# A change to a kernel

A Trainium2 kernel in Tile for eight cores. Each change is traced through the code before it is run; then its result is given, and at the end why.

## The inputs

From the reference program:

~~~python
kernel_name = 'mk_flamingo_gated_d2_seqx_r4_8155ad'
~~~

The reference program's inputs, by name, type and shape, before any split over the cores:

~~~text
x: bfloat16 [8, 256, 256]
ctx_1024: bfloat16 [8, 256, 256]
g_xattn: bfloat16 [2]
g_ffn: bfloat16 [2]
L0_xattn_Wq: bfloat16 [256, 256]
L0_xattn_bq: bfloat16 [256]
L0_xattn_Wk: bfloat16 [256, 256]
L0_xattn_bk: bfloat16 [256]
L0_xattn_Wv: bfloat16 [256, 256]
L0_xattn_bv: bfloat16 [256]
L0_xattn_Wo: bfloat16 [256, 256]
L0_xattn_bo: bfloat16 [256]
L0_ffn_norm_scale: bfloat16 [256]
L0_ffn_w_router: bfloat16 [8, 256]
L0_ffn_w_up: bfloat16 [8, 1024, 256]
L0_ffn_w_down: bfloat16 [8, 256, 512]
L1_xattn_Wq: bfloat16 [256, 1024]
L1_xattn_Wkv: bfloat16 [256, 2048]
L1_xattn_Wo: bfloat16 [1024, 256]
L1_xattn_bo: bfloat16 [256]
L1_ffn_wi: bfloat16 [1024, 256]
L1_ffn_bi: bfloat16 [1024]
L1_ffn_wo: bfloat16 [256, 1024]
L1_ffn_bo: bfloat16 [256]
L1_ffn_lora_A: bfloat16 [8, 16, 256]
L1_ffn_lora_B: bfloat16 [8, 1024, 16]
L1_ffn_gate_w: bfloat16 [8, 256]
L1_ffn_gate_b: bfloat16 [8]
~~~

## The kernel

This version passes the check below.

~~~python
import concourse.tile as tile
from concourse import mybir
from concourse.masks import make_identity
BF = mybir.dt.bfloat16
F32 = mybir.dt.float32
I32 = mybir.dt.int32
AF = mybir.ActivationFunctionType
ALU = mybir.AluOpType
AX = mybir.AxisListType
LOW, HIGH = 1e-25, 1e25
CORES = ("core_a", "core_b", "hbm")
ALL = [list(range(8))]
ORDER = """
w6 n10* msk* vq* Kmm* z10* T10* V0p* n11* c10* Kact* Ke0* q00* gates* w1 S00* z11* T11* V0e* c11* vT* q01* V1p*
cb* S10* V1e* xp0* o00* S11* e00* w1 wr1* p10* wr2* p20* w1 p30* xp1* w2 p40* o01* p50* silu* A0g* e01* r10* p11*
A0u* r20* p21* r50* kk0* kk1* p31* r30* A0h* A1m* p41* r51* kk2* p51* r40* A0d* kk3* B0m* A1h* A0a* A1d* r11*
B0h* r21* A1a* B1m* r31* kv0* r41* B0d* B1h* B0a* kv1* A2m* B1d* B1a* kv2* A2h* A3m* kv3* small* A3h* A2d* A2a*
B2m* B2h* A3d* A3a* B3m* B3h* B2d* B2a* A4m* A4h* B3d* B3a* A5m* A5h* A4d* A4a* lb2* A6m* A6h* A5d* A5a* A7m*
ffn* A6d* A6a* exp* A7h* B4m* A7d* A7a* a.stats3* B4h* a.z3* B5m* B4d* B4a* a.t3* B5h* a.q* B5d* a.s0* B5a* B6m*
a.s1* B6h* a.av0* a.s2* B6d* B6a* a.av1* a.to0* B7m* B7h* a.s3* a.av2* B7d* a.av3* a.ok* w2 B7a* a.to1* w1 b.stats3*
a.wo* w3 b.z3* b.t3* w2 b.q* a.stats4* b.s0* b.s1* w2 a.z4* a.t4* a.route* a.low* b.av0* b.s2* a.base0* b.av1*
b.s3* b.to0* a.mask* a.lora0* a.weigh* b.av2* a.base1* b.av3* b.ok* b.to1* a.lora1* w1 b.wo* b.stats4* a.fin* w4 b.z4*
b.t4* b.route* b.low* b.base0* b.mask* b.base1* b.lora0* b.lora1* b.weigh* b.fin*
"""
def input_shard_spec():
    return {"x": (CORES, None, None), "ctx_1024": (CORES, None, None)}
def kernel(tc, ins, outs):
    nc = tc.nc
    ins = {k: a[:] for k, a in ins.items()}
    out = outs[0][:]
    with tc.block(schedule_with_timeline_sim=True):
        with tc.sbuf_pool(name="sb", bufs=1) as sb, tc.sbuf_pool(name="wk", bufs=3) as wk, \
                tc.psum_pool(name="ps", bufs=1) as ps:
            _body(tc, nc, ins, out, sb, wk, ps)
def _body(tc, nc, ins, out, sb, wk, ps):
    def T(shape, dt, name):
        return sb.tile(shape, dt, name=name)
    def W(shape, dt, name, bufs=3):
        r = wk.tile(shape, dt, name=name, tag=name, bufs=bufs)
        print("TILE", name, bufs, nc.next_id(), flush=True)
        return r
    def P(tag, shape, dt=F32):
        r = ps.tile(shape, dt, name=tag, tag=tag, bufs=5 if tag == "mi" else 1)
        print("TILE", tag, 5 if tag == "mi" else 1, nc.next_id(), flush=True)
        return r
    AB = ("a", "b")
    mm = nc.tensor.matmul
    v = nc.vector
    gp = nc.gpsimd
    act = nc.scalar.activation
    SL = [slice(0, 128), slice(128, 256)]
    def load_w(name, k, f, eng):
        w = T([128, k, f], BF, "w_" + name)
        eng.dma_start(out=w[:], in_=ins[name].rearrange("(k p) f -> p k f", p=128))
        return w
    def row(dst, name, f, eng):
        src = ins[name]
        if len(src.shape) == 1:
            src = src.rearrange("(o f) -> o f", f=f)
        eng.dma_start(out=dst, in_=src)
    def bcast(name, n, eng):
        t = T([128, n], BF, "bc_" + name)
        eng.dma_start(out=t[:], in_=ins[name].partition_broadcast(128))
        return t
    x = T([128, 2, 256], BF, "x")
    nc.scalar.dma_start(out=x[:], in_=ins["x"][0].rearrange("(t p) f -> p t f", p=128))
    ctxT = T([128, 2, 256], BF, "ctxT")
    nc.sync.dma_start_transpose(out=ctxT[:], in_=ins["ctx_1024"][0])
    vqr = T([2, 256], BF, "vq")
    row(vqr[0:1, :], "L0_xattn_bq", 256, nc.scalar)
    row(vqr[1:2, :], "L0_xattn_bk", 256, nc.scalar)
    wk0 = load_w("L0_xattn_Wk", 2, 256, gp)
    wq0 = load_w("L0_xattn_Wq", 2, 256, nc.sync)
    wv0 = load_w("L0_xattn_Wv", 2, 256, nc.sync)
    bo0 = bcast("L0_xattn_bo", 256, nc.scalar)
    nc.scalar.preload_act_table_set("exp_and_others")
    ident = T([128, 128], BF, "ident")
    make_identity(nc, ident[:])
    ones = T([128, 128], BF, "ones")
    v.memset(ones[:], 1.0)
    wide = T([128, 512], BF, "wide")
    v.memset(wide[:], 0.0)
    va = T([16, 256], BF, "va")
    vb = T([16, 256], BF, "vb")
    v.memset(va[:], 0.0)
    v.memset(vb[:], 0.0)
    v0 = T([128, 2, 16, 17], BF, "v0")
    v.memset(v0[:, :, :, 16:17], 1.0)
    v1 = T([128, 2, 16, 65], BF, "v1")
    v.memset(v1[:, :, :, 64:65], 1.0)
    mhalf = T([128, 1], F32, "mhalf")
    v.memset(mhalf[:], -0.5)
    gv = T([128, 4], BF, "gv")
    gp.dma_start(out=gv[:, 0:2], in_=ins["g_xattn"].partition_broadcast(128))
    gp.dma_start(out=gv[:, 2:4], in_=ins["g_ffn"].partition_broadcast(128))
    wo0 = load_w("L0_xattn_Wo", 2, 256, gp)
    iota8 = T([128, 8], F32, "iota8")
    gp.iota(iota8[:], pattern=[[1, 8]], base=0, channel_multiplier=0, allow_small_or_imprecise_dtypes=True)
    def tie_1(w):
        ab = W([128, 2, 8], BF, "ab8", 2)
        v.scalar_tensor_tensor(ab[:], w, -1.0, w, ALU.mult, ALU.max)
        return ab
    def tie_2(ab, nm):
        pa = P("w", [128, 2, 8])
        mm(pa[:], ones[:], ab[:], start=True, stop=True)
        yield
        mx = W([128, 1], F32, "mx8", 2)
        v.tensor_reduce(out=mx[:], in_=pa[:], axis=AX.XY, op=ALU.max)
        yield
        tb = T([128, 8], F32, nm)
        v.tensor_scalar(tb[:], iota8[:], mx[:], -(2.0 ** -24), ALU.mult, ALU.mult)
        return tb
    wup, wdn = {}, {}
    def load_experts(e, n):
        a = T([128, 2, n * 1024], BF, f"wup{e}")
        nc.sync.dma_start_transpose(out=a[:], in_=ins["L0_ffn_w_up"][e:e + n].rearrange("e f d -> (e f) d"))
        b = T([128, 4, n * 256], BF, f"wdn{e}")
        nc.sync.dma_start_transpose(out=b[:], in_=ins["L0_ffn_w_down"][e:e + n].rearrange("e f d -> (e f) d"))
        for i in range(n):
            wup[e + i] = a[:, :, i * 1024:(i + 1) * 1024]
            wdn[e + i] = b[:, :, i * 256:(i + 1) * 256]
    row(va[0:1, :], "L0_xattn_bv", 256, nc.sync)
    row(va[1:2, :], "L0_ffn_norm_scale", 256, nc.sync)
    row(va[2:10, :], "L0_ffn_w_router", 256, nc.sync)
    row(vb[0:8, :], "L1_ffn_gate_w", 256, nc.sync)
    gb = bcast("L1_ffn_gate_b", 8, nc.sync)
    wkv = T([128, 2, 2048], BF, "wkv")
    nc.sync.dma_start(out=wkv[:], in_=ins["L1_xattn_Wkv"].rearrange("(k p) f -> p k f", p=128))
    load_experts(0, 1)
    load_experts(1, 1)
    load_experts(2, 2)
    load_experts(4, 2)
    load_experts(6, 2)
    wq1 = load_w("L1_xattn_Wq", 2, 1024, nc.sync)
    wo1 = load_w("L1_xattn_Wo", 8, 256, nc.sync)
    bo1 = bcast("L1_xattn_bo", 256, nc.sync)
    lb = T([128, 8, 8, 16], BF, "lb")
    nc.sync.dma_start(out=lb[:], in_=ins["L1_ffn_lora_B"].rearrange("e (p i) r -> p e i r", i=8))
    aT = T([128, 2, 128], BF, "aT")
    nc.sync.dma_start_transpose(out=aT[:], in_=ins["L1_ffn_lora_A"].rearrange("e r d -> (e r) d"))
    woT = T([128, 8, 256], BF, "woT")
    nc.sync.dma_start_transpose(out=woT[:], in_=ins["L1_ffn_wo"])
    wiT = T([128, 2, 1024], BF, "wiT")
    nc.sync.dma_start_transpose(out=wiT[:], in_=ins["L1_ffn_wi"])
    bo2 = bcast("L1_ffn_bo", 256, nc.sync)
    bi8 = T([8, 128], BF, "bi8")
    nc.sync.dma_start(out=bi8[:], in_=ins["L1_ffn_bi"].rearrange("(c f) -> c f", f=128))
    def stats(src, nm):
        st = W([128, 6], F32, "st", 4)
        mv = W([128, 2], F32, "mv" + nm, 2)
        v.bn_stats(out=st[:], in_=src)
        yield
        v.bn_aggr(out=mv[:], in_=st[:])
        yield
        return mv
    def rsqrt(dst, var, eps, nm):
        ve = W([128, 1], F32, "ve" + nm, 2)
        v.tensor_scalar(ve[:], var, eps, None, ALU.add)
        gp.tensor_tensor(dst, ve[:], mhalf[:], ALU.pow)
    def rstd_of(mv, nm):
        r = W([128, 1], F32, "r" + nm, 2)
        rsqrt(r[:], mv[:, 1:2], 1e-5, nm)
        return r
    def transpose2(src, tag, dst_name, eng="v"):
        pt = P(tag, [128, 2, 128], BF)
        for k in range(2):
            nc.tensor.transpose(pt[:, k, :], src[:, k * 128:(k + 1) * 128], ident[:])
        yield
        dst = W([128, 2, 128], BF, dst_name, 2)
        if eng == "v":
            v.tensor_copy(dst[:], pt[:])
        else:
            act(out=dst[:], in_=pt[:], func=AF.Copy)
        return dst
    D = {}
    S = {}
    inv = [T([128, 32], F32, f"inv{i}") for i in range(2)]
    def step(f):
        S[f.__name__] = f
        return f
    def per_half(f):
        for s_ in range(2):
            S[f"{f.__name__}{s_}"] = lambda s_=s_: f(s_)
        return f
    def columns(src, n, name, tag):
        pt = P(tag, [128, 2, n], BF)
        for k in range(2):
            nc.tensor.transpose(pt[:, k, :], src[:, k * 128:(k + 1) * 128], ident[0:n, 0:n])
        yield
        c = T([128, 2, n], F32, name)
        v.tensor_copy(c[:], pt[:])
        return c
    def warm(n):
        wp = P("w", [128, 512])
        for _ in range(n):
            mm(wp[:], ones[:], wide[:], start=True, stop=True)
    @per_half
    def n1(s):
        D["mv1", s] = mv = yield from stats(x[:, s, :], "1")
        D["r1", s] = rstd_of(mv, "1")
    msk_ = T([128, 2], F32, "msk")
    kb = T([128, 2, 2], F32, "kb")
    kT = [[T([128, 256], BF, f"kT{k}{b}") for b in range(2)] for k in range(2)]
    @step
    def msk():
        v.tensor_reduce(out=msk_[:, 0:1], in_=ident[:].rearrange("p (j r) -> p j r", r=32)[:, :, 0:16], axis=AX.XY, op=ALU.add)
        v.tensor_scalar(msk_[:, 1:2], msk_[:, 0:1], -1.0, 1.0, ALU.mult, ALU.add)
    vqT = {}
    @step
    def vq():
        vqT[0] = c = yield from columns(vqr, 2, "vqT", "b")
        yield
        for k in range(2):
            v.tensor_scalar(kb[:, k, :], msk_[:], c[:, k, 1:2], None, ALU.mult)
    def kmm(k):
        D["pk", k] = pk = P("mi", [128, 256])
        for c in range(2):
            mm(pk[:], wk0[:, c, k * 128:(k + 1) * 128], ctxT[:, c, :], start=c == 0, stop=c == 1)
    @step
    def Kmm():
        kmm(0)
        yield
        kmm(1)
    @step
    def Ke0():
        v.tensor_scalar(kT[0][0][:], D["pk", 0][:], msk_[:, 0:1], kb[:, 0, 0:1], ALU.mult, ALU.add)
    @step
    def Kact():
        for k, b in ((0, 1), (1, 1), (1, 0)):
            act(out=kT[k][b][:], in_=D["pk", k][:], func=AF.Identity, scale=msk_[:, b:b + 1], bias=kb[:, k, b:b + 1])
            yield
    @per_half
    def z1(s):
        D["z1", s] = z = W([128, 256], BF, "z1", 2)
        v.tensor_scalar(z[:], x[:, s, :], D["mv1", s][:, 0:1], D["r1", s][:], ALU.subtract, ALU.mult)
    @per_half
    def T1(s):
        D["t1", s] = pt = P(AB[s], [128, 2, 128], BF)
        for k in range(2):
            nc.tensor.transpose(pt[:, k, :], D["z1", s][:, k * 128:(k + 1) * 128], ident[:])
    @per_half
    def c1(s):
        D["zT", s] = z = W([128, 2, 128], BF, "zT1", 2)
        v.tensor_copy(z[:], D["t1", s][:])
    @per_half
    def q0(s):
        pq = P(AB[s], [128, 2, 128])
        for k in range(2):
            for c in range(2):
                mm(pq[:, k, :], wq0[:, c, k * 128:(k + 1) * 128], D["zT", s][:, c, :], start=c == 0, stop=c == 1)
        yield
        D["q", s] = q = W([128, 2, 128], BF, "qT0", 2)
        v.tensor_tensor(q[:], pq[:], vqT[0][:, :, 0:1].to_broadcast([128, 2, 128]), ALU.add)
    def vproj(t):
        D["pv", t] = pv = P("a" if t else "mi", [128, 256])
        for c in range(2):
            mm(pv[:], ctxT[:, c, SL[t]], wv0[:, c, :], start=c == 0, stop=c == 1)
    def vevac(t):
        v.tensor_copy(v0[:, t, :, 0:16], D["pv", t][:].rearrange("p (h r) -> p h r", r=16))
    for t_ in range(2):
        S[f"V{t_}p"] = lambda t_=t_: vproj(t_)
        S[f"V{t_}e"] = lambda t_=t_: vevac(t_)
    def scores(s, kt):
        tiles = [P("mi", [128, 4, 128]) for _ in range(4)]
        for g in range(4):
            for j in range(4):
                sl = slice(32 * j, 32 * j + 32)
                mm(tiles[j][:, g, :], kT[g // 2][g % 2][sl, SL[kt]], D["q", s][sl, g // 2, :], start=True, stop=True)
        for j in range(4):
            yield
            D["P", s, kt, j] = p = W([128, 4, 128], BF, "P0", 12)
            act(out=p[:], in_=tiles[j][:], func=AF.Exp, scale=0.25)
            if kt == s:
                gp.memset(p[64:128, :, 0:64], 0.0)
    S["S00"] = lambda: scores(0, 0)
    S["S10"] = lambda: scores(1, 0)
    S["S11"] = lambda: scores(1, 1)
    @per_half
    def o0(s):
        o = P(AB[s], [128, 16, 17])
        for j in range(4):
            for g in range(4):
                h = (g // 2) * 8 + 2 * j + g % 2
                for kt in range(s + 1):
                    mm(o[:, h, :], D["P", s, kt, j][:, g, :], v0[:, kt, h, :], start=kt == 0, stop=kt == s)
        D["o", s] = o
    @per_half
    def e0(s):
        o = D["o", s]
        rl = inv[s][:, 0:16]
        v.reciprocal(rl, o[:, :, 16])
        yield
        D["on", s] = on = W([128, 16, 16], BF, "on0")
        v.tensor_tensor(on[:], o[:, :, 0:16], rl.unsqueeze(2).to_broadcast([128, 16, 16]), ALU.mult)
    tg = T([128, 4], F32, "tg")
    TX0, TX1, TF0, TF1 = (tg[:, i:i + 1] for i in range(4))
    qtr = T([128, 2], F32, "qtr")
    cbt = T([128, 256], F32, "cb")
    xp = T([128, 2, 256], F32, "xp")
    xnT, wu, acc = [None, None], [None, None], [None, None]
    vTc = {}
    @step
    def gates():
        act(out=tg[:], in_=gv[:], func=AF.Tanh)
    @step
    def vT():
        vTc[0] = c = yield from columns(va, 16, "vT", "a")
        yield
        v.tensor_scalar(c[:, :, 1:2], c[:, :, 1:2], (1 + 1e-6) ** -0.5, None, ALU.mult)
        v.tensor_scalar(qtr[:, 0:1], TF0, 0.5, None, ALU.mult)
        v.tensor_scalar(qtr[:, 1:2], TF0, -0.5, None, ALU.mult)
    @step
    def cb():
        bvb = T([128, 2], BF, "bvb")
        v.tensor_copy(bvb[:], vTc[0][:, :, 0])
        yield
        pp = P("b", [128, 256])
        for k in range(2):
            mm(pp[:], bvb[:, k:k + 1].to_broadcast([128, 128]), wo0[:, k, :], start=k == 0, stop=k == 1)
        yield
        v.tensor_tensor(cbt[:], pp[:], bo0[:], ALU.add)
    def xpre(s):
        v.scalar_tensor_tensor(xp[:, s, :], cbt[:], TX0, x[:, s, :], ALU.mult, ALU.add)
    S["xp0"], S["xp1"] = (lambda: xpre(0)), (lambda: xpre(1))
    @per_half
    def p1(s):
        D["oT", s] = yield from transpose2(D["on", s][:].rearrange("p h r -> p (h r)"), AB[s], "oT0")
    @per_half
    def p2(s):
        pp = P(AB[s], [128, 256])
        for k in range(2):
            mm(pp[:], D["oT", s][:, k, :], wo0[:, k, :], start=k == 0, stop=k == 1)
        yield
        D["x1", s] = x1 = W([128, 256], F32, "x1", 2)
        v.scalar_tensor_tensor(x1[:], pp[:], TX0, xp[:, s, :], ALU.mult, ALU.add)
    @per_half
    def p3(s):
        D["mv2", s] = mv = yield from stats(D["x1", s][:], "2")
        D["r2", s] = r2 = W([128, 2], F32, "r2", 2)
        rsqrt(r2[:, 0:1], mv[:, 1:2], 1e-11 / (1 + 1e-6), "2")
        yield
        rsqrt(r2[:, 1:2], mv[:, 1:2], 1e-5, "2b")
    @per_half
    def p4(s):
        D["zh", s] = zh = W([128, 256], BF, "zh", 2)
        v.tensor_scalar(zh[:], D["x1", s][:], D["mv2", s][:, 0:1], D["r2", s][:, 0:1], ALU.subtract, ALU.mult)
    @per_half
    def p5(s):
        D["pt", s] = pt = P(AB[s], [128, 2, 128], BF)
        for k in range(2):
            nc.tensor.transpose(pt[:, k, :], D["zh", s][:, k * 128:(k + 1) * 128], ident[:])
        yield
        xnT[s] = xn = W([128, 2, 128], BF, "xnT", 2)
        v.tensor_tensor(xn[:], pt[:], vTc[0][:, :, 1:2].to_broadcast([128, 2, 128]), ALU.mult)
    wrf = T([128, 2, 8], F32, "wrf")
    wrh = T([128, 2, 8], BF, "wrh")
    wrl = T([128, 2, 8], BF, "wrl")
    @step
    def wr1():
        vt = vTc[0]
        for k in range(2):
            v.tensor_scalar(wrf[:, k, :], vt[:, k, 2:10], vt[:, k, 1:2], None, ALU.mult)
        yield
        v.tensor_copy(wrh[:], wrf[:])
        D["ab"] = tie_1(wrf[:])
        yield
        v.tensor_tensor(wrl[:], wrf[:], wrh[:], ALU.subtract)
    @step
    def wr2():
        D["tb0"] = yield from tie_2(D["ab"], "tb0")
    @per_half
    def r1(s):
        D["zhT", s] = zhT = W([128, 2, 128], BF, "zhT", 2)
        act(out=zhT[:], in_=D["pt", s][:], func=AF.Copy)
        yield
        zr = W([128, 256], F32, "zr", 2)
        v.tensor_scalar(zr[:], D["x1", s][:], D["mv2", s][:, 0:1], D["r2", s][:, 0:1], ALU.subtract, ALU.mult)
        yield
        D["zl", s] = zl = W([128, 256], BF, "zl", 2)
        v.tensor_tensor(zl[:], zr[:], D["zh", s][:], ALU.subtract)
    @per_half
    def r2(s):
        D["zlT", s] = yield from transpose2(D["zl", s], "w", "zlT", "s")
    @per_half
    def r3(s):
        zhT, zlT = D["zhT", s], D["zlT", s]
        pr = P("w", [128, 8])
        n = 0
        for k in range(2):
            for a, w in ((zhT, wrh), (zhT, wrl), (zlT, wrh)):
                mm(pr[:], a[:, k, :], w[:, k, :], start=n == 0, stop=n == 5)
                n += 1
        yield
        D["sc", s] = sc, m8 = yield from ranked(pr, D["tb0"][:], "a")
        yield
        D["th", s] = th = W([128, 1], F32, "th", 2)
        v.tensor_tensor(th[:], m8[:, 0:1], m8[:, 1:2], ALU.subtract)
        yield
        act(out=th[:], in_=th[:], func=AF.Tanh, scale=0.5)
    @per_half
    def r4(s):
        (sc, m8), th = D["sc", s], D["th", s]
        mv, r2_, x1 = D["mv2", s], D["r2", s], D["x1", s]
        w12 = W([128, 2], F32, "w12", 2)
        v.tensor_scalar(w12[:, 1:2], th[:], qtr[:, 1:2], qtr[:, 0:1], ALU.mult, ALU.add)
        v.tensor_scalar(w12[:, 0:1], th[:], TF0, None, ALU.mult)
        yield
        w = W([128, 8], F32, "wu", 2)
        v.tensor_scalar(w[:], sc[:], m8[:, 0:1], w12[:, 0:1], ALU.is_ge, ALU.mult)
        o8 = W([128, 8], F32, "o8", 2)
        v.tensor_scalar(o8[:], sc[:], m8[:, 1:2], w12[:, 1:2], ALU.is_ge, ALU.mult)
        yield
        v.tensor_tensor(w[:], w[:], o8[:], ALU.add)
        wu[s] = w
    @per_half
    def r5(s):
        mv, r2_, x1 = D["mv2", s], D["r2", s], D["x1", s]
        ab = W([128, 2], F32, "ab", 2)
        v.tensor_scalar(ab[:, 0:1], r2_[:, 1:2], TF0, 1.0, ALU.mult, ALU.add)
        v.tensor_scalar(ab[:, 1:2], r2_[:, 1:2], TF0, mv[:, 0:1], ALU.mult, ALU.mult)
        yield
        a = W([128, 256], F32, "acc", 2)
        gp.tensor_scalar(a[:], x1[:], ab[:, 0:1], ab[:, 1:2], ALU.mult, ALU.subtract)
        acc[s] = a
    def ranked(ps_, bias, nm):
        sc = W([128, 8], F32, "sc" + nm, 2)
        v.tensor_tensor(sc[:], ps_[:], bias, ALU.add)
        yield
        m8 = W([128, 8], F32, "m8" + nm, 2)
        v.max(m8[:], sc[:])
        return sc, m8
    hid = {}
    gu = {}
    def unit_g(s, e):
        gu[s, e] = P("mi", [128, 4, 128])
        unit_bank(s, e, gu[s, e], 512)
    def unit_bank(s, e, dst, f0):
        for c in range(4):
            for k in range(2):
                mm(dst[:, c, :], wup[e][:, k, f0 + c * 128:f0 + (c + 1) * 128], xnT[s][:, k, :], start=k == 0, stop=k == 1)
    def unit_u(s, e, by_tanh=False):
        pg = gu[s, e]
        pu = P("mi", [128, 4, 128])
        unit_bank(s, e, pu, 0)
        yield
        if by_tanh:
            th = W([128, 4, 128], F32, "tg")
            act(out=th[:], in_=pg[:], func=AF.Tanh, scale=0.5)
            yield
            ub = W([128, 4, 128], BF, "ub")
            act(out=ub[:], in_=pu[:], func=AF.Copy, scale=0.5)
            hid[s, e] = pg, th, ub
        else:
            sg = W([128, 4, 128], BF, "sg")
            act(out=sg[:], in_=pg[:], func=AF.Silu)
            hid[s, e] = pu, sg
    def unit_mm(s, e, by_tanh=False):
        unit_g(s, e)
        yield
        yield from unit_u(s, e, by_tanh)
    def unit_h(s, e):
        h = W([128, 4, 128], BF, "h")
        if len(hid[s, e]) == 3:
            pg, th, ub = hid[s, e]
            t2 = W([128, 4, 128], BF, "t2")
            v.scalar_tensor_tensor(t2[:], th[:], 1.0, pg[:], ALU.add, ALU.mult)
            yield
            v.tensor_tensor(h[:], t2[:], ub[:], ALU.mult)
        else:
            pu, sg = hid[s, e]
            v.tensor_tensor(h[:], pu[:], sg[:], ALU.mult)
        hid[s, e] = h
    def unit_d(s, e):
        h = hid[s, e]
        y = P(AB[s], [128, 256])
        for c in range(4):
            mm(y[:], h[:, c, :], wdn[e][:, c, :], start=c == 0, stop=c == 3)
        hid[s, e] = y
    def unit_a(s, e):
        y = hid[s, e]
        v.scalar_tensor_tensor(acc[s][:], y[:], wu[s][:, e:e + 1], acc[s][:], ALU.mult, ALU.add)
    kT1 = T([128, 8, 256], BF, "kT1")
    def l1_keys(i2):
        pp = P("mi", [128, 2, 256])
        for i in range(2):
            for k in range(2):
                mm(pp[:, i, :], wkv[:, k, (i2 * 2 + i) * 128:(i2 * 2 + i + 1) * 128], ctxT[:, k, :], start=k == 0, stop=k == 1)
        yield
        act(out=kT1[:, i2 * 2:i2 * 2 + 2, :], in_=pp[:], func=AF.Copy)
    def l1_values(t, n):
        pp = P("mi", [128, 512])
        for k in range(2):
            mm(pp[:], ctxT[:, k, SL[t]], wkv[:, k, 1024 + n * 512:1024 + (n + 1) * 512], start=k == 0, stop=k == 1)
        yield
        act(out=v1[:, t, n * 8:(n + 1) * 8, 0:64], in_=pp[:].rearrange("p (h r) -> p h r", r=64), func=AF.Copy)
    vU = T([128, 2, 16], F32, "vU")
    vUb = T([128, 2, 16], BF, "vUb")
    sel = T([128, 8, 128], BF, "sel")
    mod8 = T([128, 8], F32, "mod8")
    rep8 = T([8, 16, 8], BF, "rep8")
    biR = T([128, 128], BF, "biR")
    lb2 = T([128, 8, 8, 16], BF, "lb2")
    gbt = T([128, 8], F32, "gbt")
    def l1_small():
        pt = P("mi", [128, 2, 16], BF)
        for k in range(2):
            nc.tensor.transpose(pt[:, k, :], vb[:, k * 128:(k + 1) * 128], ident[0:16, 0:16])
        yield
        v.tensor_copy(vU[:], pt[:])
        yield
        v.tensor_copy(vUb[:], vU[:])
        ab = tie_1(vU[:, :, 0:8])
        yield
        tb = yield from tie_2(ab, "tb1")
        yield
        v.tensor_tensor(gbt[:], gb[:], tb[:], ALU.add)
    bT = T([128, 1024], BF, "bT")
    c2 = T([128, 256], BF, "c2")
    def l1_ffn_operands():
        pt = P("mi", [128, 8, 128], BF)
        for i in range(8):
            nc.tensor.transpose(pt[:, i, :], lb2[:, i, :, :], ident[:])
        yield
        act(out=bT[:].rearrange("q (p i) -> q i p", i=8), in_=pt[:], func=AF.Copy)
        v.tensor_scalar(c2[:], bo2[:], 2.0, None, ALU.mult)
        yield
        pb = P("mi", [128, 128])
        mm(pb[:], rep8[:].rearrange("k a c -> k (a c)"), bi8[:], start=True, stop=True)
        yield
        v.tensor_scalar(biR[:], pb[:], 0.0625, None, ALU.mult)
    mine = [T([128, 256], BF, f"mine{t}") for t in range(2)]
    every = [T([128, 8, 256], BF, f"every{t}") for t in range(2)]
    def l1(s, tiles=False):
        tag = AB[s]
        t = {}
        steps = {}
        def step(f):
            steps[f.__name__] = f
            return f
        def norm(src, nm):
            mv = yield from stats(src, nm)
            return mv, rstd_of(mv, nm)
        @step
        def stats3():
            t["n3"] = yield from norm(acc[s][:], "3")
        @step
        def z3():
            mv, r = t["n3"]
            z = W([128, 256], BF, "z3", 2)
            v.tensor_scalar(z[:], acc[s][:], mv[:, 0:1], r[:], ALU.subtract, ALU.mult)
            t["z3"] = z
            yield
            x2p = W([128, 256], F32, "x2p", 2)
            gp.tensor_tensor(x2p[:], bg1[:], acc[s][:], ALU.add)
            t["x2p"] = x2p
        @step
        def t3():
            t["z3T"] = yield from transpose2(t["z3"], tag, "z3T")
            t["q1"] = [W([128, 4, 128], BF, f"q1{i}", 2) for i in range(2)]
            t["on"] = W([128, 16, 64], BF, "on1", 2)
            t["oT"] = [W([128, 4, 128], BF, f"oT1{i}", 2) for i in range(2)]
        @step
        def q():
            for i4 in range(2):
                pp = P("mi", [128, 4, 128])
                for i in range(4):
                    for k in range(2):
                        mm(pp[:, i, :], wq1[:, k, (i4 * 4 + i) * 128:(i4 * 4 + i + 1) * 128], t["z3T"][:, k, :], start=k == 0, stop=k == 1)
                yield
                if i4:
                    v.tensor_copy(t["q1"][i4][:], pp[:])
                else:
                    act(out=t["q1"][i4][:], in_=pp[:], func=AF.Copy)
                yield
        def heads(i2):
            sj = [P("mi", [128, 2, 2, 128]) for _ in range(2)]
            for i in range(2):
                i8 = i2 * 2 + i
                for kt in range(2):
                    for j in range(2):
                        sl = slice(64 * j, 64 * j + 64)
                        mm(sj[j][:, i, kt, :], kT1[sl, i8, SL[kt]], t["q1"][i8 // 4][sl, i8 % 4, :], start=True, stop=True)
            t["p", i2] = []
            for j in range(2):
                yield
                p = W([128, 2, 2, 128], BF, "P1", 6)
                act(out=p[:], in_=sj[j][:], func=AF.Exp, scale=0.125)
                t["p", i2].append(p)
        def av(i2):
            po = P(tag, [128, 4, 65])
            for j in range(2):
                for i in range(2):
                    for kt in range(2):
                        mm(po[:, i * 2 + j, :], t["p", i2][j][:, i, kt, :], v1[:, kt, i2 * 4 + i * 2 + j, :], start=kt == 0, stop=kt == 1)
            yield
            rl = inv[s][:, 16 + i2 * 4:20 + i2 * 4]
            v.reciprocal(rl, po[:, :, 64])
            yield
            v.tensor_tensor(t["on"][:, i2 * 4:i2 * 4 + 4, :], po[:, :, 0:64], rl.unsqueeze(2).to_broadcast([128, 4, 64]), ALU.mult)
        def to(i4):
            pt = P(tag, [128, 4, 128], BF)
            for i in range(4):
                nc.tensor.transpose(pt[:, i, :], t["on"][:].rearrange("p h r -> p (h r)")[:, (i4 * 4 + i) * 128:(i4 * 4 + i + 1) * 128], ident[:])
            yield
            v.tensor_copy(t["oT"][i4][:], pt[:])
        for n in range(4):
            steps[f"s{n}"] = lambda n=n: heads(n)
            steps[f"av{n}"] = lambda n=n: av(n)
        steps["to0"], steps["to1"] = (lambda: to(0)), (lambda: to(1))
        @step
        def wo():
            pp = P(tag, [128, 256])
            for i in range(8):
                if i == 4:
                    yield
                mm(pp[:], t["oT"][i // 4][:, i % 4, :], wo1[:, i, :], start=i == 0, stop=i == 7)
            yield
            x3 = W([128, 256], F32, "x3", 2)
            v.scalar_tensor_tensor(x3[:], pp[:], TX1, t["x2p"][:], ALU.mult, ALU.add)
            t["x3"] = x3
        @step
        def ok():
            lim = W([128, 32], F32, "lim", 1)
            gp.tensor_scalar(lim[:], inv[s][:], LOW, HIGH, ALU.max, ALU.min)
            yield
            gp.tensor_tensor(lim[:], lim[:], inv[s][:], ALU.subtract)
            gp.tensor_scalar(lim[:], lim[:], 0.0, None, ALU.is_equal)
            yield
            good = W([128, 1], BF, "good", 2)
            v.tensor_reduce(out=good[:], in_=lim[:], axis=AX.X, op=ALU.min)
            yield
            pc = P("w", [128, 1])
            mm(pc[:], ones[:], good[:], start=True, stop=True)
            yield
            v.tensor_copy(mine_ok[:, s:s + 1], pc[:])
        @step
        def stats4():
            t["n4"] = yield from norm(t["x3"][:], "4")
            gp.tensor_copy(every[s][:, 0, 0:1], t["n4"][1][:])
        @step
        def z4():
            mv, r = t["n4"]
            z = W([128, 256], BF, "z4", 2)
            v.tensor_scalar(z[:], t["x3"][:], mv[:, 0:1], r[:], ALU.subtract, ALU.mult)
            t["z4"] = z
        @step
        def t4():
            t["z4T"] = yield from transpose2(t["z4"], tag, "z4T")
        @step
        def route():
            pl = P(tag, [128, 8])
            for k in range(2):
                mm(pl[:], t["z4T"][:, k, :], vUb[:, k, 0:8], start=k == 0, stop=k == 1)
            yield
            lg, m8 = yield from ranked(pl, gbt[:], "b")
            t["m8"] = m8
            yield
            oh = W([128, 2, 8, 16], BF, "oh", 2)
            s12 = W([128, 8, 16], BF, "s12", 2)
            lgx = lg[:].unsqueeze(2).to_broadcast([128, 8, 16])
            v.tensor_scalar(oh[:, 0], lgx, m8[:, 0:1], None, ALU.is_ge)
            v.tensor_scalar(s12[:], lgx, m8[:, 1:2], None, ALU.is_ge)
            yield
            v.scalar_tensor_tensor(oh[:, 1], oh[:, 0], -2.0, s12[:], ALU.mult, ALU.add)
            t["oh"] = oh
        @step
        def low():
            pu = P("w", [128, 128])
            for k in range(2):
                mm(pu[:], aT[:, k, :], t["z4T"][:, k, :], start=k == 0, stop=k == 1)
            yield
            t["uT"] = uT = W([128, 128], BF, "uT", 2)
            act(out=uT[:], in_=pu[:], func=AF.Copy)
        def base(cg):
            pz = t["pz", cg] = P("mi", [128, 4, 128])
            mm(pz[:], biR[:], sel[:, cg * 4:cg * 4 + 4, :], start=True, stop=False)
            for cc in range(4):
                c = cg * 4 + cc
                for k in range(2):
                    mm(pz[:, cc, :], wiT[:, k, c * 128:(c + 1) * 128], t["z4T"][:, k, :], start=False, stop=False)
        @step
        def mask():
            oh, uT = t["oh"], t["uT"]
            pm = P(tag, [128, 2, 128])
            for j in range(2):
                mm(pm[:, j, :], oh[:, j], ident[:], start=True, stop=True)
            yield
            um = W([128, 2, 128], BF, "um", 2)
            v.tensor_tensor(um[:], pm[:], uT[:].unsqueeze(1).to_broadcast([128, 2, 128]), ALU.mult)
            t["um"] = um
            t["hs"] = [W([128, 4, 128], BF, f"hs{i}", 2) for i in range(2)]
        @step
        def weigh():
            m8 = t["m8"]
            ld = W([128, 8], F32, "ld", 2)
            v.tensor_scalar(ld[:], m8[:], m8[:, 0:1], None, ALU.subtract)
            yield
            le = W([128, 8], F32, "le", 2)
            ss = W([128, 1], F32, "ss", 2)
            act(out=le[:], in_=ld[:], func=AF.Exp, accum_out=ss[:])
            yield
            vs = W([128, 2], F32, "vs", 2)
            v.reciprocal(vs[:, 0:1], ss[:])
            v.tensor_scalar(vs[:, 1:2], le[:, 1:2], le[:, 0:1], TF1, ALU.add, ALU.mult)
            yield
            v.tensor_tensor(vs[:, 0:1], vs[:, 0:1], vs[:, 1:2], ALU.mult)
            t["vs"] = vs
        def lora(cg):
            pz, pd = t["pz", cg], P("mi", [128, 4, 128])
            for cc in range(4):
                c = cg * 4 + cc
                mm(pz[:, cc, :], bT[:, c * 128:(c + 1) * 128], t["um"][:, 0, :], start=False, stop=cc == 3)
            for cc in range(4):
                c = cg * 4 + cc
                mm(pd[:, cc, :], bT[:, c * 128:(c + 1) * 128], t["um"][:, 1, :], start=True, stop=True)
            yield
            z1 = W([128, 4, 128], F32, "z1st", 1)
            act(out=z1[:], in_=pz[:], func=AF.Copy)
            yield
            ra = W([128, 4, 128], BF, "ra", 2)
            act(out=ra[:], in_=z1[:], func=AF.Relu)
            yield
            z2 = W([128, 4, 128], BF, "z2nd", 2)
            v.tensor_tensor(z2[:], pd[:], z1[:], ALU.add)
            yield
            v.scalar_tensor_tensor(t["hs"][cg][:], z2[:], 0.0, ra[:], ALU.max, ALU.add)
        for n in range(2):
            steps[f"base{n}"] = lambda n=n: base(n)
            steps[f"lora{n}"] = lambda n=n: lora(n)
        @step
        def fin():
            py = P(tag, [128, 256])
            mm(py[:], ident[:], c2[:], start=True, stop=False)
            for c in range(8):
                if c in (0, 4):
                    yield
                mm(py[:], t["hs"][c // 4][:, c % 4, :], woT[:, c, :], start=False, stop=c == 7)
            yield
            v.scalar_tensor_tensor(mine[s][:], py[:], t["vs"][:, 0:1], t["x3"][:], ALU.mult, ALU.add)
        return (t, steps) if tiles else steps
    bg1 = T([128, 256], F32, "bg1")
    mine_ok = T([128, 2], BF, "mine_ok")
    all_ok = T([128, 8, 2], BF, "all_ok")
    def gather(s):
        with tc.collective(replica_groups=ALL, shared_outs=[every[s][:]], sems=1) as cc:
            (recv,) = cc.sems
            cc.remote_dma_broadcast_einops(every[s][:], mine[s][:], remote_sem=recv, repeat="R p f -> S p R f")
            cc.wait_inc(recv, 16, acquire=[every[s][:]])
        nc.sync.dma_start(out=out[:, SL[s], :].rearrange("b p f -> p b f"), in_=every[s][:])
    def run(r):
        if hasattr(r, "__next__"):
            for _ in r:
                pass
    def softmax(ps_, n, scale, masked):
        sc = W([128, 256], F32, "fs", 1)
        v.tensor_copy(sc[:, 0:n], ps_[:, 0:n])
        if masked:
            v.memset(sc[0:64, n - 64:n], -1e9 / scale)
        mx = W([128, 1], F32, "fm", 2)
        v.tensor_reduce(out=mx[:], in_=sc[:, 0:n], axis=AX.X, op=ALU.max)
        v.tensor_scalar(sc[:, 0:n], sc[:, 0:n], mx[:], None, ALU.subtract)
        ss = W([128, 1], F32, "fl1", 2)
        act(out=sc[:, 0:n], in_=sc[:, 0:n], func=AF.Exp, scale=scale, accum_out=ss[:])
        v.reciprocal(ss[:], ss[:])
        pb = W([128, 256], BF, "fb", 1)
        v.tensor_scalar(pb[:, 0:n], sc[:, 0:n], ss[:], None, ALU.mult)
        pt = P("mi", [128, 2, 128], BF)
        for kt in range(n // 128):
            nc.tensor.transpose(pt[:, kt, :], pb[:, SL[kt]], ident[:])
        dst = W([128, 2, 128], BF, "ft", 1)
        v.tensor_copy(dst[:, 0:n // 128, :], pt[:, 0:n // 128, :])
        return dst
    def guarded():
        for s in range(2):
            for f in ("n1", "z1", "T1", "c1", "q0"):
                run(S[f"{f}{s}"]())
            n = 128 * (s + 1)
            D["on", s] = on = W([128, 16, 16], BF, "on0")
            for g in range(4):
                for j in range(4):
                    h = (g // 2) * 8 + 2 * j + g % 2
                    sl = slice(32 * j, 32 * j + 32)
                    sp = P("mi", [128, 256])
                    mm(sp[:, 0:n], D["q", s][sl, g // 2, :], kT[g // 2][g % 2][sl, 0:n], start=True, stop=True)
                    pT = softmax(sp, n, 0.25, True)
                    o = P("w", [128, 16])
                    for kt in range(s + 1):
                        mm(o[:], pT[:, kt, :], v0[:, kt, h, 0:16], start=kt == 0, stop=kt == s)
                    v.tensor_copy(on[:, h, :], o[:])
            for f in ("p1", "p2", "p3", "p4", "p5", "r1", "r2", "r3", "r4", "r5"):
                run(S[f"{f}{s}"]())
            for e in range(8):
                for f in (unit_mm, unit_h, unit_d, unit_a):
                    run(f(s, e))
            t, st = l1(s, True)
            for f in ("stats3", "z3", "t3", "q"):
                run(st[f]())
            for h in range(16):
                i8, j = h // 2, h % 2
                sl = slice(64 * j, 64 * j + 64)
                sp = P("mi", [128, 256])
                mm(sp[:], t["q1"][i8 // 4][sl, i8 % 4, :], kT1[sl, i8, :], start=True, stop=True)
                pT = softmax(sp, 256, 0.125, False)
                o = P("w", [128, 64])
                for kt in range(2):
                    mm(o[:], pT[:, kt, :], v1[:, kt, h, 0:64], start=kt == 0, stop=kt == 1)
                v.tensor_copy(t["on"][:, h, :], o[:])
            for f in ("to0", "to1", "wo", "stats4", "z4", "t4", "route", "low", "base0", "base1", "mask", "weigh", "lora0",
                      "lora1", "fin"):
                run(st[f]())
        gather(0)
        gather(1)
    def late_setup():
        yield from l1_small()
        yield
        v.tensor_reduce(out=mod8[:], in_=ident[:].rearrange("p (a c) -> p c a", c=8), axis=AX.X, op=ALU.add)
        gp.tensor_copy(sel[:], mod8[:].unsqueeze(2).to_broadcast([128, 8, 128]))
        gp.tensor_copy(rep8[:], ident[0:8, 0:8].unsqueeze(1).to_broadcast([8, 16, 8]))
    def ffn_setup():
        gp.tensor_scalar(bg1[:], bo1[:], TX1, None, ALU.mult)
        yield from l1_ffn_operands()
    S["small"], S["ffn"] = late_setup, ffn_setup
    S["lb2"] = lambda: gp.tensor_copy(lb2[:], lb[:].rearrange("p e i r -> p i e r"))
    S["silu"] = lambda: nc.scalar.preload_act_table_set("silu_and_others")
    S["exp"] = lambda: nc.scalar.preload_act_table_set("exp_and_others")
    for i in range(4):
        S[f"kk{i}"] = lambda i=i: l1_keys(i)
        S[f"kv{i}"] = lambda i=i: l1_values(i // 2, i % 2)
    L1 = {"a": l1(0), "b": l1(1)}
    E = mybir.EngineType
    with tc.manual_schedule(engines={E.PE, E.Activation, E.DVE}):
        live = {}
        def begin(tok):
            if tok in S:
                return S[tok]()
            if tok[0] in "AB":
                st, e, what = "AB".index(tok[0]), int(tok[1]), tok[2]
                if what == "m":
                    return unit_mm(st, e, st == 1 and e >= 4)
                return {"g": unit_g, "u": unit_u, "h": unit_h, "d": unit_d, "a": unit_a}[what](st, e)
            c, n = tok.split(".")
            return L1[c][n]()
        def begin_dbg(tok):
            print("SEG", tok, nc.next_id(), flush=True)
            r = begin(tok)
            print("END", tok, nc.next_id(), flush=True)
            return r
        def issue(tok):
            if tok not in live:
                r = begin_dbg(tok)
                live[tok] = r if hasattr(r, "__next__") else iter(())
            print("SEG", tok, nc.next_id(), flush=True)
            r = next(live[tok], live) is not live
            print("END", tok, nc.next_id(), flush=True)
            return r
        for tok in ORDER.split():
            if tok[0] == "w" and tok[1:].isdigit():
                warm(int(tok[1:]))
            elif tok[-1] == "*":
                while issue(tok[:-1]):
                    pass
            else:
                issue(tok)
    with tc.collective(replica_groups=ALL, shared_outs=[all_ok[:]], sems=1) as cc:
        (recv,) = cc.sems
        cc.remote_dma_broadcast_einops(all_ok[:], mine_ok[:], remote_sem=recv, repeat="R p f -> S p R f")
        cc.wait_inc(recv, 16, acquire=[all_ok[:]])
    few = T([1, 16], F32, "few")
    gp.tensor_scalar(few[:], all_ok[0:1, :, 0:2].rearrange("p r f -> p (r f)"), 127.5, None, ALU.is_lt)
    for n in (8, 4, 2, 1):
        gp.tensor_tensor(few[:, 0:n], few[:, 0:n], few[:, n:2 * n], ALU.add)
    unsafe = T([1, 1], I32, "unsafe")
    gp.tensor_copy(unsafe[:], few[:, 0:1])
    gather(0)
    gather(1)
    again = nc.values_load(unsafe[0:1, 0:1], min_val=0, max_val=16)
    with tc.If(again != 0, preferred_fallthrough_block=False):
        guarded()
~~~

## The check

Each version is built for the chip and then run in the instruction-level simulator with its race detector on. The run must end, and the outputs must be finite and agree with the reference within bounds. A version can fail by a data race, a semaphore race, a deadlock, NaN or inf, wrong values, a read of memory that it has not written, or a refusal by the build. The simulator fills memory that was never written with NaN and refuses most reads of bytes that still belong to an earlier tile. Tile gives a tile its slot at its first write; tiles of one tag take their slots in the order in which the code first writes them, while other ready work may be reordered; a deadlock over slots is found when the kernel is built.

## Change 1, to the kernel above

~~~diff
--- before.py
+++ after.py
@@ -11,16 +11,25 @@
 CORES = ("core_a", "core_b", "hbm")
 ALL = [list(range(8))]
 ORDER = """
-w6 n10* msk* vq* Kmm* z10* T10* V0p* n11* c10* Kact* Ke0* q00* gates* w1 S00* z11* T11* V0e* c11* vT* q01* V1p*
-cb* S10* V1e* xp0* o00* S11* e00* w1 wr1* p10* wr2* p20* w1 p30* xp1* w2 p40* o01* p50* silu* A0g* e01* r10* p11*
-A0u* r20* p21* r50* kk0* kk1* p31* r30* A0h* A1m* p41* r51* kk2* p51* r40* A0d* kk3* B0m* A1h* A0a* A1d* r11*
-B0h* r21* A1a* B1m* r31* kv0* r41* B0d* B1h* B0a* kv1* A2m* B1d* B1a* kv2* A2h* A3m* kv3* small* A3h* A2d* A2a*
-B2m* B2h* A3d* A3a* B3m* B3h* B2d* B2a* A4m* A4h* B3d* B3a* A5m* A5h* A4d* A4a* lb2* A6m* A6h* A5d* A5a* A7m*
-ffn* A6d* A6a* exp* A7h* B4m* A7d* A7a* a.stats3* B4h* a.z3* B5m* B4d* B4a* a.t3* B5h* a.q* B5d* a.s0* B5a* B6m*
-a.s1* B6h* a.av0* a.s2* B6d* B6a* a.av1* a.to0* B7m* B7h* a.s3* a.av2* B7d* a.av3* a.ok* w2 B7a* a.to1* w1 b.stats3*
-a.wo* w3 b.z3* b.t3* w2 b.q* a.stats4* b.s0* b.s1* w2 a.z4* a.t4* a.route* a.low* b.av0* b.s2* a.base0* b.av1*
-b.s3* b.to0* a.mask* a.lora0* a.weigh* b.av2* a.base1* b.av3* b.ok* b.to1* a.lora1* w1 b.wo* b.stats4* a.fin* w4 b.z4*
-b.t4* b.route* b.low* b.base0* b.mask* b.base1* b.lora0* b.lora1* b.weigh* b.fin*
+w6 gates msk n10 Kmm n10 n10 n11 n11 n11 z10 vq vq Kmm vq Kact Kact T10 V0p c10 q00 Ke0 V0e small z11 T11 q00
+Kact c11 small S00 S00 S00 q01 q01 V1p Kact V1e small S00 S00 w1 vT vT S10 S10 S10 S10 S10 vT wr1 wr1 cb o00 e00
+cb wr2 S11 e00 p10 cb xp0 wr1 S11 S11 S11 p10 kv1 wr2 wr2 S11 p20 p20 p30 kv0 kk0 kk0 silu p30 p30 p30 p40 o01
+e01 kv0 kv1 kv2 p50 r10 r10 r10 e01 p50 kk1 r50 p11 A0g kv2 r50 r20 kk1 p11 p21 A0u r20 r30 A1m xp1 p21 p31 r30
+A0u p31 r30 r30 r30 A3m p31 p31 A0h r40 A1m A2m A1m A1h A0d A3m A3m kk2 p41 p51 A2m A2m r40 r40 A0a p51 A2h A1d
+B0m kk2 B0m A3h r11 r11 r11 A4m A4m B0m A4m r21 r21 A1a A2d r51 B5m B0h A4h r31 r31 r31 B5m B5m B5m r51 A2a B5h
+r31 B1m B1m B1m r31 r41 r41 A3d B0d A3a B2m A5m B2m r41 B0a B1h B2m A6m B1d A5m A5m A7m B2h A4d B1a B3m A4a A5h
+A6m A6m B2d A6h B2a A5d A5a A7m A7m B3m B3m A7h B4m B3h A6d B4m B4m B4m A6a exp B3d B4h lb2 B3a B4h A7d A7a
+a.stats3 B6m B5h B6m B6m B6m a.stats3 a.stats3 B4d B7m B4a B7m B6h B5d a.z3 B6h B5a B7m B7m B7h kv3 kv3 a.t3 a.t3
+kk3 kk3 B7h B6d B6a a.q B7d a.q a.s0 a.s0 a.s0 B7a a.q b.stats3 a.q a.s1 a.s1 ffn a.s1 a.av0 b.stats3 b.stats3
+a.av0 a.s2 a.av0 small small a.s2 a.s2 b.z3 w1 a.av1 a.av1 a.av1 b.t3 b.t3 ffn a.s3 a.z3 small a.s3 a.s3 small
+small a.av2 b.q a.av2 a.av2 b.q b.q a.av3 a.av3 b.s0 a.av3 b.q b.s1 b.s0 a.to0 a.to0 ffn ffn b.s0 b.av0 b.av0
+b.av0 a.to1 a.to1 a.ok b.s3 b.s1 b.s1 b.s2 b.s2 b.s2 b.av1 b.av1 b.av1 a.ok a.ok a.wo a.wo a.wo b.av2 b.s3 b.s3
+b.av2 b.av2 a.stats4 a.stats4 a.stats4 a.ok b.av3 b.av3 b.av3 b.to1 a.z4 b.to1 a.t4 a.t4 a.ok b.to0 b.to0 a.route
+a.route a.route a.low b.wo b.ok b.wo a.low a.weigh a.route a.route a.mask a.base1 a.base0 b.ok a.weigh b.z3 b.ok
+b.ok b.wo b.stats4 b.stats4 b.stats4 a.mask a.weigh a.lora0 a.lora0 a.lora0 b.z4 b.t4 b.t4 b.route a.q a.lora0
+b.route a.lora1 b.ok a.lora1 b.low b.route b.route b.route b.base1 b.low a.lora0 b.mask b.base0 b.mask b.lora0
+b.fin a.lora1 a.lora1 a.lora1 b.weigh b.lora0 b.lora0 a.weigh a.fin b.lora0 a.fin b.weigh a.fin b.lora1 b.lora1
+b.lora1 a.fin b.lora0 w2 b.fin b.lora1 b.lora1 b.weigh b.q w2 b.fin b.weigh b.fin
 """
 def input_shard_spec():
     return {"x": (CORES, None, None), "ctx_1024": (CORES, None, None)}
@@ -36,13 +45,9 @@
     def T(shape, dt, name):
         return sb.tile(shape, dt, name=name)
     def W(shape, dt, name, bufs=3):
-        r = wk.tile(shape, dt, name=name, tag=name, bufs=bufs)
-        print("TILE", name, bufs, nc.next_id(), flush=True)
-        return r
+        return wk.tile(shape, dt, name=name, tag=name, bufs=bufs)
     def P(tag, shape, dt=F32):
-        r = ps.tile(shape, dt, name=tag, tag=tag, bufs=5 if tag == "mi" else 1)
-        print("TILE", tag, 5 if tag == "mi" else 1, nc.next_id(), flush=True)
-        return r
+        return ps.tile(shape, dt, name=tag, tag=tag, bufs=5 if tag == "mi" else 1)
     AB = ("a", "b")
     mm = nc.tensor.matmul
     v = nc.vector
@@ -840,19 +845,11 @@
                 return {"g": unit_g, "u": unit_u, "h": unit_h, "d": unit_d, "a": unit_a}[what](st, e)
             c, n = tok.split(".")
             return L1[c][n]()
-        def begin_dbg(tok):
-            print("SEG", tok, nc.next_id(), flush=True)
-            r = begin(tok)
-            print("END", tok, nc.next_id(), flush=True)
-            return r
         def issue(tok):
             if tok not in live:
-                r = begin_dbg(tok)
+                r = begin(tok)
                 live[tok] = r if hasattr(r, "__next__") else iter(())
-            print("SEG", tok, nc.next_id(), flush=True)
-            r = next(live[tok], live) is not live
-            print("END", tok, nc.next_id(), flush=True)
-            return r
+            return next(live[tok], live) is not live
         for tok in ORDER.split():
             if tok[0] == "w" and tok[1:].isdigit():
                 warm(int(tok[1:]))
~~~

### Trace

1. Hunks in order.
   - ORDER is rewritten. Starred tokens (run to exhaustion) become bare tokens (one `next` each), so generators interleave. This touches PSUM tags `a`, `b`, `w` (1 bank each) and `mi` (5), and the issue order on PE, Activation and DVE.
   - `W` and `P` lose their prints and `nc.next_id()` calls. Tile shapes, tags and `bufs` stay.
   - `begin_dbg` and the prints in `issue` go; `issue` still returns `next(live[tok], live) is not live`.

2. Hunks 2 and 3: the same tiles are returned and the same generators advanced. `nc.next_id()` only fed a print. No operand or byte count changes.

3. Question: is each generator issued often enough?
   - `n1` has 3 segments: `n10` ×3, `n11` ×3.
   - `vq` has 3: three. `Kact` issues its three activations in the first three of four tokens.
   - `scores` has 5 (matmuls, then four exps): S00 is 3+2, S10 5, S11 1+3+1.
   - `p3` has 4, `r3` 5, `r4` 3: p30 1+3, r30 1+1+3, r31 3+1+1, and r40 and r41 three each.
   - `small` has 8 (l1_small 7, then mod8/sel/rep8): 3 early, 2 after `a.av0`, 3 around `a.s3`.
   - `ffn` has 4: 1, 1, 2.
   - Tanh units (B4–B7) have 4 for `m` and 2 for `h`. B5m is 1+3; B5h appears once after `A2a` and again after the first `B6m`.
   - `ok` has 5, `route` 5, `weigh` 4, `lora` 5, `fin` 4. b.fin: after `b.lora0`, twice after `w2`, and last. b.lora0: 1+2+1+1. b.lora1: 3+2. b.weigh: four, the fourth just before the last `b.fin`.
   - The extra `a.q` and `b.q` tokens are the empty fifth segments. Nothing is left unfinished.

4. Question: does any segment read a value written only later?
   - Early: `gates` leads, before `vT` (TF0) and `xp0` (TX0). The third `vq` writes kb before `Kact`. The third `Kact` and `Ke0` precede S00. The third `vT` precedes `wr1`, which scales by `vt[:, k, 1:2]`. The last `wr2` sets `D["tb0"]` before the second r30.
   - `r10` reads `D["pt", 0]`, set in the first `p50` segment. `A0a` follows r40's third and r50's second; `B0a` follows r41's third and r51's second.
   - `lb2` precedes `ffn`. `rep8` is in the eighth `small`, before the third `ffn` reads it.
   - `bg1` is written by the first `ffn`, before the second `a.z3` computes x2p. b's second z3 precedes the third `b.wo`, which reads `t["x2p"]`.
   - `a.s2` uses `q1[1]`, written by the fourth `a.q`. `b.s3` follows the fourth `b.q`. kv0–kv3 all precede `a.av0`; kk3 precedes `a.s3`.
   - b.fin's second segment reads hs[0] after the fifth `b.lora0`; its third reads hs[1] after the fifth `b.lora1`. All writers come first.

5. Question: can a one-bank tag deadlock, with a new tile's matmul ahead of the old tile's last read in these fixed queues?
   - Tag `a`: T10/c10, q00 (second segment before V1p), V1p/V1e, vT (copied before o00), o00/e00 (second before p10), p10, p20, p50 (both pt readers before A0d). Then A0d/A0a to A7d/A7a strictly alternate, followed by a.t3, av0, av1, av2, av3, to0, to1, wo, t4, route, mask, fin, each read out before the next begins.
   - Tag `b`: vq, T11, q01, cb (third segment before o01), o01/e01, p11, p21, p51 (with r11's read before B0d), B0–B7 alternating, b.t3, av0, av1, av2, av3, to1, to0, wo, t4, route, mask, fin. `b.fin` opens early, after the second `b.mask`, and no other `b` tile follows.
   - Tag `w`: a.ok's matmul is its fourth segment and the copy its fifth. Between them run b.av3, b.to1, a.z4 and a.t4, none on `w`. `a.low` starts after and is copied before b.ok's fourth; b.ok's fifth precedes `b.low`. Clean.

6. Tag `mi`, five banks.
   - S11 holds 4 and kv1 takes the fifth.
   - Around A2m: A1g, A1u, A3g, A2g make 4; A1m's silu and A1h then free two.
   - At the first B3m: A5u, A6g, A7g, B3g make 4. `A5h` frees one before A6u.
   - B5g is held until B5h's first segment; at most 3 are open there.
   - b.s0 and b.s1 hold 4; one is read before the pb matmul, giving 4. b.s3 then brings b.s1+b.s3 to 4.
   - At the end: pd1, b pz1, b pz0, b pd0 make 4.
   - Strict rotation also holds: A5g would need B5g's bank (read by B5h), and b.q would need the ffn bank (read by the second `ffn`).

7. SBUF work tags, where slots go in order of first write.
   - `h` (3): A0, A1, A2, A3, B0, A4, B1, B2, A5, A6, A7, B3, B4, B5, B6, B7. B5's `W` call is early but its first write is in the second B5h, so it comes 14th, after A7d. Others: A4h after A2's matmul was issued (A1d, A1a, A2d precede A4h); B1h after A3d; B2h after B0d; B3h after A5d.
   - `sg` (3): each fourth silu follows the matching h, as with A2's after A0h and B3's after A5h.
   - `tg`, `ub`, `t2` (3): B7's, the fourth of each, come after both B4h and both B5h segments.
   - `P1` (6): a.s3 after av0; b.s0 after av1; b.s1 after av2; b.s2 after av3; b.s3 after b.av0.
   - `z1st` (1): a.lora1's second follows a.lora0's fourth; b.lora0's second follows a.lora1's fourth; b.lora1's second follows b.lora0's fourth.
   - `lim` (1): b.ok's first follows a.ok's third. No cycle appears.

8. Question: does reordering the readers of one bank risk a collision, r10 on ScalarE now ahead of p50's VectorE read? The Trainium skill says two engines on one bank and quadrant collide, reads included. Both go through the tracked tile `pt`, and `manual_schedule` fixes only order; the tile dependencies still add the waits.

9. Activation tables: the last S11 exp precedes `silu`. Every Silu (through B3m's third) precedes `exp`. Attention exps and B6/B7 tanh come after, as before. The Trainium skill lists tanh in the exp set.

10. Accumulation: `pz` opens with `start=True` over its whole bank and stays in its own `mi` bank until lora's last matmul; `py` likewise in `a` or `b`. No second group clears their bits in between.

11. Weighing: the riskiest new accesses are the early-opened B5 unit and `b.fin`. They close on B5h's second token after `A7d`, and on the fifth `b.lora0` and `b.lora1` tokens ahead of b.fin's second and third. No fault was found; the forecast is a pass.

Verdict before the run: it passes the check (chance of passing: 91 in 100).

### Result

The version passed the check.

## Why change 1 passed

A near version deadlocked:

~~~text
concourse.bass_interp.DeadlockException: Deadlock detected!
Tile w_1468 (needed by I-1469, InstMatmult from kernel.py::201) is waiting for a slot of tag 'w' (without tag= or offset=, a tile's tag is its name) of pool 'ps' (bufs=1); all of that tag's slots are held by w_1466.
If the tiles on a line above must be live at the same time, raise bufs= for their tag or give some of them another tag.
Core 0, ins I-1470, InstMatmult from kernel.py::201 deadlocked waiting for instruction I-1469, InstMatmult from kernel.py::201 to start in instruction I-1470
[cut]
~~~

From that version to this one:

~~~diff
--- before.py
+++ after.py
@@ -25,10 +25,10 @@
 small a.av2 b.q a.av2 a.av2 b.q b.q a.av3 a.av3 b.s0 a.av3 b.q b.s1 b.s0 a.to0 a.to0 ffn ffn b.s0 b.av0 b.av0
 b.av0 a.to1 a.to1 a.ok b.s3 b.s1 b.s1 b.s2 b.s2 b.s2 b.av1 b.av1 b.av1 a.ok a.ok a.wo a.wo a.wo b.av2 b.s3 b.s3
-b.av2 b.av2 a.stats4 a.stats4 a.stats4 a.ok w3 b.av3 b.av3 b.av3 w2 b.to1 a.z4 b.to1 a.t4 a.t4 a.ok b.to0 b.to0
-a.route a.route a.route a.low w1 b.wo b.ok b.wo a.low a.weigh a.route a.route a.mask a.base1 a.base0 b.ok a.weigh
-b.z3 b.ok b.ok b.wo b.stats4 b.stats4 b.stats4 a.mask a.weigh a.lora0 a.lora0 a.lora0 b.z4 b.t4 b.t4 w1 b.route
-a.q a.lora0 b.route a.lora1 b.ok a.lora1 b.low b.route b.route b.route b.base1 b.low a.lora0 b.mask b.base0
-b.mask b.lora0 b.fin a.lora1 a.lora1 a.lora1 b.weigh b.lora0 b.lora0 a.weigh a.fin b.lora0 a.fin b.weigh a.fin
-b.lora1 b.lora1 b.lora1 a.fin b.lora0 w2 b.fin b.lora1 b.lora1 b.weigh b.q w2 b.fin b.weigh b.fin
+b.av2 b.av2 a.stats4 a.stats4 a.stats4 a.ok b.av3 b.av3 b.av3 b.to1 a.z4 b.to1 a.t4 a.t4 a.ok b.to0 b.to0 a.route
+a.route a.route a.low b.wo b.ok b.wo a.low a.weigh a.route a.route a.mask a.base1 a.base0 b.ok a.weigh b.z3 b.ok
+b.ok b.wo b.stats4 b.stats4 b.stats4 a.mask a.weigh a.lora0 a.lora0 a.lora0 b.z4 b.t4 b.t4 b.route a.q a.lora0
+b.route a.lora1 b.ok a.lora1 b.low b.route b.route b.route b.base1 b.low a.lora0 b.mask b.base0 b.mask b.lora0
+b.fin a.lora1 a.lora1 a.lora1 b.weigh b.lora0 b.lora0 a.weigh a.fin b.lora0 a.fin b.weigh a.fin b.lora1 b.lora1
+b.lora1 a.fin b.lora0 w2 b.fin b.lora1 b.lora1 b.weigh b.q w2 b.fin b.weigh b.fin
 """
 def input_shard_spec():
~~~

Tag `w` has one PSUM bank: `bufs=5 if tag == "mi" else 1`. Each bare token is now one segment, so `pc` in `ok` stays open from the fourth `a.ok` (matmul) to the fifth (`v.tensor_copy(mine_ok...)`). Here only `b.av3`, `b.to1`, `a.z4` and `a.t4` lie between, none on `w`. The bank is therefore read out before `a.low` claims it, and `a.low` is copied before the fourth `b.ok`.

The near version put `w3` straight after the fourth `a.ok`. `warm` opens a new `w` tile, and its matmul cannot start until `pc` is copied. `b.av3`'s matmuls sit behind it on PE. Its VectorE reads come before the fifth `a.ok`'s copy on DVE, so PE waits on DVE and DVE on PE.

The message gives `w_1468` waiting while `w_1466` holds tag `w`. It names no token, but line 201 is the `mm` in `warm`. Only one id, that of a single matmul, lies between the two tiles, and I-1470 is a second warm matmul. Among the warm tokens only `w3`, straight after `pc`'s one matmul, fits.

The edit also removed `w2` in the same gap, `w1` inside `a.low`, and `w1` between `b.ok`'s fourth and fifth (those alone: not run). The starred `a.ok*` ran both segments together. The rule, one slot for tag `w` in a fixed order, comes from the code and the message.

The trace in hindsight. Step 5 decided it: it traced the `a.ok` gap, saw nothing on `w` inside it, and placed `a.low` and `b.ok` after. Step 5's `w` list omits `wr2`, `r2`, `r3`, `small` and the warm tiles; recounted, `small`'s `pa` is reduced by its fifth token before the `w1` after `b.z3`, and `b.low` is copied before the closing `w2` tokens. Step 9 names B6/B7 tanh after `exp` but leaves out B4 and B5, whose tanh now runs before it. The pass settles the slot order of steps 5 to 7 for the build; it settles nothing about table sets on the chip.

To carry over. When whole-run tokens are split into interleaved segments under a fixed engine order, check for every one-slot PSUM tag that no other token, warm-up matmuls included, opens that tag between a tile's matmul and its last read.
